# A change to a kernel

A Trainium2 kernel in raw Bass. Each change is traced through the code before it is run; then its result is given, and at the end why.

## The inputs

The reference program's inputs, by name, type and shape:

~~~text
x: float32 [16, 128, 1024]
ctx_4096: float32 [16, 128, 1024]
mask_SxS2_bk0: bool [128, 128]
L0_xattn_w_q: float32 [1024, 1024]
L0_xattn_w_k: float32 [256, 1024]
L0_xattn_w_v: float32 [256, 1024]
L0_xattn_w_out: float32 [1024, 1024]
L0_ffn_w12: float32 [2048, 1024]
L0_ffn_b12: float32 [2048]
L0_ffn_w3: float32 [1024, 1024]
L0_ffn_b3: float32 [1024]
~~~

## The kernel

This version passes the check below. Parts that the changes do not touch are left out, as marked.

~~~python
from contextlib import ExitStack
import concourse.bass as bass
from concourse import mybir
F32 = mybir.dt.float32
F16 = mybir.dt.float16
BF16 = mybir.dt.bfloat16
U32 = mybir.dt.uint32
U8 = mybir.dt.uint8
ALU = mybir.AluOpType
ACT = mybir.ActivationFunctionType
AX_X = mybir.AxisListType.X
RMAX = bass.bass_isa.ReduceOp.max
P = 128
D = 1024
KC = D // P
SEQ = 128
HEADS, GROUPS, DH = 32, 8, 32
HPG = HEADS // GROUPS
KV = GROUPS * DH
TOK = 16 * SEQ
U = 2
AB = U * SEQ
NB = TOK // AB
FB = 512
NF = TOK // FB
FT = FB // P
M = D
MC = M // P
HALF = 512
EPS = 1e-5
VW = DH + 2
EXPONENT = 0x7F800000
MASKED = -(2.0 ** 100)
XN_SCALE = 2.0 ** 8
W_SCALE = 2.0 ** 13
Q_FACTOR = 2.0 ** -13 * DH ** -0.5
KV_FACTOR = 2.0 ** -20
C_SCORE = 2.0 ** -14
C_OUT = 2.0 ** -19
C_HID = 2.0 ** -21
C_FFN = 2.0 ** -26
NDMA_STACK = 12
def xattn_ffn(nc, x, ctx_t, mask, wq_t, wk_t, wv_t, wo_t, w12_t, b12_t, w3_t, b3_row, out):
    x_blocks = x.rearrange("(b u p) d -> b p u d", b=NB, p=P)
    x1_dram = nc.dram_tensor("x1_scratch", (TOK, D), F32, kind="Internal").ap()
# ... lines 46 to 48 left out
    def at(blocks, i):
        return blocks[bass.ds(i, 1)].rearrange("o p u d -> (o p) u d")
    with ExitStack() as stack:
        def sb(name, shape, dt):
            return stack.enter_context(nc.sbuf_tensor(name, shape, dt))
        def sem(name):
            return stack.enter_context(nc.semaphore(name))
# ... lines 56 to 59 left out
        def carve(arena, at_, n, dt=F16):
            w = n * (2 if dt is F32 else 1)
            v = arena[:, at_:at_ + w]
            return (v.bitcast(dt) if dt is F32 else v), at_ + w
# ... lines 64 to 119 left out
        NW = GROUPS + 2 + 4 + MC + 4
        NSCALE = NW - (MC - 1)
        CH_Q, CH_K, CH_V, CH_O = 0, GROUPS, GROUPS + 1, GROUPS + 2
# ... lines 123 to 137 left out
        c_out = sb("c_out", [P, 4], F32)
        ctx_exp_kept = sb("ctx_exp_kept", [P, 1], F32)
        w12_part = sb("w12_part", [P, 1], F32)
        c_hid = sb("c_hid", [P, 1], F32)
        c_hid_inv = sb("c_hid_inv", [P, 1], F32)
        hid_scale = sb("hid_scale", [P, 1], F32)
        c_ffn = sb("c_ffn", [P, 4], F32)
        bound = sb("bound", [P, 8], F32)
        row_max = sb("row_max", [P, 4, U * HPG], F32)
        neg_max = sb("neg_max", [P, 4, U * HPG], F32)
        inv_sum = sb("inv_sum", [P, U * HPG], F32)
        stats = sb("stats", [P, 2, 6], F32)
        moments = sb("moments", [P, 2, 2], F32)
        var_scaled = sb("var_scaled", [P, 2], F32)
        rstd = sb("rstd", [P, 2], F32)
        minus_half = sb("minus_half", [P, 1], F32)
        bank = [stack.enter_context(nc.psum_tensor(f"bank{i}", [P, HALF], F32)) for i in range(8)]
        B_SCORE, B_TURN, B_AV, B_ATTN_T, B_DENSE = bank[0:2], bank[2:4], bank[4], bank[5], bank[6:8]
        B_FFN = bank[4:8]
        B_XT = bank[0:4]
        s_mask, s_b12, s_b3 = sem("mask_loaded"), sem("b12_loaded"), sem("b3_loaded")
        s_wload = [sem(f"weights_loaded_{i}") for i in range(8)]
        s_wload += [sem(f"weights_loaded_{i}") if i in (11, 14, 15) else None for i in range(8, 16)]
        s_wlook, s_w12max, s_w12init = sem("w12_looked_at"), sem("w12_max_step"), sem("w12_max_init")
        s_wmax, s_wtop, s_wscale = sem("w_max_done"), sem("w_top_done"), sem("w_scale_done")
        s_whi, s_wready = sem("w_hi_done"), sem("w_ready")
        s_wscaled, s_wpool = sem("w_scaled_on_pool"), sem("w_ready_on_pool")
        s_ident, s_vinit, s_maskadd = sem("ident_done"), sem("v_init_done"), sem("mask_add_done")
        s_xfirst = sem("first_row_tile_loaded")
        s_xload, s_ctxload, s_xres = sem("x_loaded"), sem("ctx_loaded"), sem("x_res_loaded")
        s_ctxmax, s_ctxtop, s_ctxscale, s_ctx = sem("ctx_max_done"), sem("ctx_top_done"), sem("ctx_scale_done"), sem("ctx_ready")
        s_ctxhi = sem("ctx_hi_done")
        s_norm, s_stat, s_var, s_rstd = sem("norm_done"), sem("stats_done"), sem("var_done"), sem("rstd_done")
        s_xt, s_xthi, s_xn = sem("x_turned"), sem("xn_hi_done"), sem("xn_ready")
        s_dense, s_dhi, s_dread = sem("dense_done"), sem("dense_hi_done"), sem("dense_read")
        s_qst = [sem("q_stack_loaded_0"), sem("q_stack_loaded_1")]
        s_kst = sem("k_stack_loaded")
        s_score, s_sread, s_neg, s_prob = sem("score_done"), sem("score_read"), sem("neg_max_done"), sem("prob_done")
        s_pt, s_pthi, s_ptread = sem("prob_turned"), sem("prob_t_hi_done"), sem("prob_t_ready")
        s_av, s_inv, s_avread = sem("av_done"), sem("inv_sum_done"), sem("attn_ready")
        s_ot, s_othi, s_otread = sem("attn_turned"), sem("attn_t_hi_done"), sem("attn_t_ready")
        s_cout, s_x1 = sem("c_out_done"), sem("x1_stored")
        s_chain, s_alone = sem("vector_chain"), sem("waits_alone")
        s_const, s_const3 = sem("ffn_consts_done"), sem("ffn_out_consts_done")
        s_scales, s_ctxstep = sem("block_scales_done"), sem("ctx_step_done")
        s_bmax, s_btop = sem("b_max_done"), sem("b_top_done")
        s_yload, s_yres, s_yresb = sem("y_loaded"), sem("y_res_loaded"), sem("y_res_with_b3")
        s_yt, s_ythi, s_yn = sem("y_turned"), sem("yn_hi_done"), sem("yn_ready")
        s_h, s_silu, s_gated, s_hhi, s_hid = sem("h_done"), sem("silu_done"), sem("gated_done"), sem("hid_hi_done"), sem("hid_ready")
        s_y, s_yread, s_out = sem("y_done"), sem("ffn_bank_read"), sem("out_stored")
        block = stack.enter_context(nc.Block())
        def dense0(t):
            return 0 if isinstance(t, int) and t == 0 else 16 * t - 4
        Q, K, V = 0, 1, 2
        ORDER_FIRST = [(Q, m) for m in range(GROUPS)] + [(K, 0), (K, 1), (V, 0), (V, 1)]
        ORDER = [(Q, 0), (Q, 1), (Q, 2), (Q, 3), (Q, 4), (Q, 5), (K, 0), (Q, 6), (Q, 7), (K, 1), (V, 0), (V, 1)]
        K_AT, V_AT = (5, 7), (9, 10)
        def number(t, kind, i):
            return (ORDER_FIRST if isinstance(t, int) and t == 0 else ORDER).index((kind, i))
        def dense_bank(t, kind, i):
            return B_DENSE[number(t, kind, i) % 2]
        STEPS = GROUPS + 4
        CTX_SCALE_AT = 1
        ROWS_AT, ROWS_AT_END = GROUPS, 6
        def alone(engine):
            engine.sem_inc(s_alone, 1)
        chunks = []
        for m in range(GROUPS):
            chunks.append((CH_Q + m, wq_t[m], m, 1, wq[:, 0, m], wq[:, 1, m]))
        chunks.append((CH_K, wk_t, 0, 2, wk[:, 0], wk[:, 1]))
        chunks.append((CH_V, wv_t, 2, 2, wv[:, 0], wv[:, 1]))
        for k in range(4):
            quarter = [wo[:, k // 2, part, :, 256 * (k % 2):256 * (k % 2) + 256] for part in range(2)]
            chunks.append((CH_O + k, wo_t[k], 2 * (k % 2), 2, quarter[0], quarter[1]))
        for m in range(MC):
            slot = (0, 2, 8 + 3, 0, 2, 8 + 6, 8 + 7, 0)[m]
            chunks.append((CH_12 + m, w12_t[m], slot, 2 if slot < 8 else 1, w12[:, m, 0], w12[:, m, 1]))
        for k in range(4):
            quarter = [w3[:, k // 2, part, :, 256 * (k % 2):256 * (k % 2) + 256] for part in range(2)]
            chunks.append((CH_3 + k, w3_t[k], 2 * (k % 2), 2, quarter[0], quarter[1]))
        last_user, w_arrival, loads = [None] * 16, [], [0] * 16
        for n, (_, _, slot, width, _, _) in enumerate(chunks):
            free_after = [last_user[s] for s in range(slot, slot + width) if last_user[s] is not None]
            for s in range(slot, slot + width):
                last_user[s] = n
            loads[slot] += 16
            w_arrival.append((free_after, loads[slot]))
        def stage(n):
            _, _, slot, width, _, _ = chunks[n]
            if slot >= 8:
                return arena_in[:, 4096 * (slot - 8):4096 * (slot - 7)].bitcast(F32)
            if slot >= 4:
                return score[:, slot - 4, :, :].rearrange("p u n -> p (u n)")
            return wstage[:, slot * 1024:(slot + width) * 1024]
        def scale_of(n):
            return n if n <= CH_12 else CH_12 if n < CH_3 else n - (MC - 1)
        def col(n):
            return slice(scale_of(n), scale_of(n) + 1)
        W_OUT_AT = {GROUPS: CH_O + 1, GROUPS + 2: CH_O + 2, STEPS: CH_O + 3}
        W_OUT_SUM_AT = {GROUPS + 1: CH_O + 2, GROUPS + 3: CH_O + 3}
        W12_AT = {GROUPS + 1: CH_12, GROUPS + 2: CH_12 + 1, STEPS: CH_12 + 2}
        W12_ON_POOL = (CH_12 + 2, CH_12 + 4, CH_12 + 6)
        W12_AT_END = {0: CH_12 + 3, 1: CH_12 + 4, 2: CH_12 + 5, 3: CH_12 + 6, STEPS: CH_12 + 7}
        def ready(n):
            if n in W12_ON_POOL:
                return s_wpool, W12_ON_POOL.index(n) + 1
            return s_wready, sum(k not in W12_ON_POOL for k in range(n + 1))
        def split_in(t):
            if isinstance(t, int) and t == 1:
                return W_OUT_AT
            if isinstance(t, int) and t == NB - 1:
                return W12_AT
            if isinstance(t, int) and t == NB:
                return W12_AT_END
            return {}
        def rows_dst(t):
            if isinstance(t, int) and t >= NB:
                return yn[:, :, :, AB * (t - NB):AB * (t - NB) + AB]
            return xn
        @block.sync
        def _(sp):
            def load_chunk(n):
                for last in sorted(set(w_arrival[n][0])):
                    sp.wait_ge(*ready(last))
                if n == CH_12 + 2:
                    sp.wait_ge(s_dense, dense0(NB - 1) + number(NB - 1, Q, GROUPS - 1) + 1)
                if n in (CH_12 + 5, CH_12 + 6):
                    sp.wait_ge(s_dense, dense0(NB - 1) + GROUPS + 4)
                sp.dma_start(stage(n), chunks[n][1]).then_inc(s_wload[chunks[n][2]], 16)
            def load_ctx(t):
                sp.wait_ge(s_ctx, 4 * t)
                alone(sp)
                sp.dma_start(ctx_in[:, :], ctx_t[bass.ds(t, 1)].rearrange("o p n -> (o p) n")).then_inc(s_ctxload, 16)
            def stack_q(t, half):
                sp.wait_ge(s_dread, dense0(t) + number(t, Q, 4 * half + 3) + 1)
                for j in range(HPG):
                    for r, part in ((0, 0), (1, 1), (2, 0)):
                        sp.dma_start(q_stack[DH * r:DH * r + DH, 4 * half:4 * half + 4, j, :],
                                     q_part[DH * j:DH * j + DH, half, part]).then_inc(s_qst[half], 16)
            def stack_k(t):
                sp.wait_ge(s_dread, dense0(t) + number(t, K, 1) + 1)
                for g in range(4):
                    for r, part in ((0, 0), (1, 0), (2, 1)):
                        sp.dma_start(k_stack[DH * r:DH * r + DH, :, g, :],
                                     k_part[DH * g:DH * g + DH, part]).then_inc(s_kst, 16)
            def load_x(t):
                sp.wait_ge(s_xt, 4 * t)
                alone(sp)
                rows = at(x1_blocks, t - NB) if isinstance(t, int) and t >= NB else at(x_blocks, t)
                sp.dma_start(x_in, rows).then_inc(s_xload, 16)
            def store_x1(t):
                sp.wait_ge(s_dread, dense0(t + 1) if not (isinstance(t, int) and t == NB) else dense0(t) + 4)
                alone(sp)
                sp.dma_start(at(x1_blocks, t - 1), x_res).then_inc(s_x1, 16)
                if not (isinstance(t, int) and t == NB):
                    sp.wait_ge(s_x1, 16 * t)
                    alone(sp)
                    sp.dma_start(x_res, at(x_blocks, t)).then_inc(s_xres, 16)
            def iteration(t, early=(), late=(), tail=()):
                load_x(t + 1)
                for n in early:
                    load_chunk(n)
                for half in range(2):
                    sp.wait_ge(s_score, 16 * (t - 1) + 8 * half + 8)
                    alone(sp)
                    stack_q(t, half)
                    if half == 0 and not (isinstance(t, int) and t == NB - 1):
                        load_ctx(t + 1)
                for n in late:
                    load_chunk(n)
                sp.wait_ge(s_score, 16 * t)
                alone(sp)
                stack_k(t)
                for n in tail:
                    load_chunk(n)
            sp.dma_start(x_in[:, 0], x_blocks[0, :, 0]).then_inc(s_xfirst, 16)
            sp.dma_start(x_in[:, 1], x_blocks[0, :, 1]).then_inc(s_xload, 16)
            load_chunk(0)
            load_chunk(1)
            sp.dma_start(mask_u8[:, :], mask).then_inc(s_mask, 16)
            load_chunk(2)
            load_chunk(3)
            sp.dma_start(ctx_in[:, :], ctx_t[0]).then_inc(s_ctxload, 16)
            for n in range(4, GROUPS):
                load_chunk(n)
            load_x(1)
            load_chunk(CH_K)
            load_chunk(CH_V)
            stack_q(0, 0)
            load_chunk(CH_O)
            load_chunk(CH_O + 1)
            stack_q(0, 1)
            stack_k(0)
            load_ctx(1)
            sp.dma_start(x_res, at(x_blocks, 0)).then_inc(s_xres, 16)
            sp.dma_start(b12[:, :], b12_t).then_inc(s_b12, 16)
# ... lines 334 to 372 left out
            sp.dma_start(b3_all, b3_row.broadcast_to([P, D])).then_inc(s_b3, 16)
            sp.wait_ge(s_dense, dense0(NB) + 4)
            sp.dma_start(y_res, at(x1_ffn, 0)).then_inc(s_yres, 16)
            ffn_block(0, True)
# ... lines 377 to 380 left out
        def _(pool):
            def top(n):
                pool.wait_ge(s_wmax, scale_of(n) + 1)
                pool.partition_all_reduce(w_top[:, col(n)], w_max[:, col(n)], P, RMAX).then_inc(s_wtop, 1)
            def chunk_lo(n):
                _, _, _, _, hi, lo = chunks[n]
                i = W12_ON_POOL.index(n)
                src = stage(n)
                pool.wait_ge(s_whi, n + 1)
                pool.tensor_tensor(src, src, w_scale[:, col(n)].broadcast_to([P, src.shape[1]]), ALU.mult)\
                    .then_inc(s_wscaled, 1)
                pool.wait_ge(s_wscaled, i + 1)
                pool.tensor_tensor(lo, src.rearrange("p (c o) -> p c o", c=KC), hi, ALU.subtract)\
                    .then_inc(s_wpool, 1)
            def root(n, r):
                pool.wait_ge(s_var, n + 1)
                pool.tensor_tensor(rstd[:, r:r + 1], var_scaled[:, r:r + 1], minus_half[:, :], ALU.pow)\
                    .then_inc(s_rstd, 1)
            def top_ctx(t):
                pool.wait_ge(s_ctxmax, t + 1)
                alone(pool)
                pool.partition_all_reduce(ctx_top[:, :], ctx_max[:, :], P, RMAX).then_inc(s_ctxtop, 1)
            def split_ctx(t, k):
# ... lines 404 to 406 left out
                if k == 0:
                    pool.wait_ge(s_ctxscale, t + 1)
                    if not (isinstance(t, int) and t == 0):
                        pool.wait_ge(s_dense, dense0(t))
                pool.tensor_tensor(hi, ctx_in[:, cols], spread, ALU.mult).then_inc(s_ctxhi, 1)
                pool.wait_ge(s_ctxhi, 8 * t + 2 * k + 1)
# ... lines 413 to 460 left out
            def ffn_block(f, prefetch):
                for u in range(FT):
                    if isinstance(f, int) and f == 0:
                        top(CH_3 + u)
                    if prefetch:
                        root(2 * NB + FT * (f + 1) + u, u % 2)
                pool.wait_ge(s_yres, 16 * f + 16)
                for u in range(FT):
                    ins = pool.tensor_tensor(y_res[:, u], y_res[:, u], b3_all, ALU.add)
                ins.then_inc(s_yresb, 1)
# ... lines 471 to 475 left out
        def _(act):
            w12_free = {CH_12: number(NB - 1, Q, GROUPS - 1) + 1, CH_12 + 5: number(NB - 1, K, 1) + 1,
                        CH_12 + 6: GROUPS + 4}
            def high(n):
                _, _, slot, _, hi, _ = chunks[n]
                act.wait_ge(s_wload[slot], w_arrival[n][1])
                act.wait_ge(s_wscale, scale_of(n) + 1)
                if n in (CH_12 + 3, CH_12 + 6, CH_12 + 7):
                    act.wait_ge(*ready(n - 1))
                if n in w12_free:
                    act.wait_ge(s_dense, dense0(NB - 1) + w12_free[n])
                if n == CH_3:
                    act.wait_ge(s_dense, dense0(NB) + 4)
                act.activation(hi, stage(n).rearrange("p (c o) -> p c o", c=KC), ACT.Copy,
                               scale=w_scale[:, col(n)]).then_inc(s_whi, 1)
            def chunk_sum(n):
                _, _, slot, _, hi, _ = chunks[n]
                act.wait_ge(s_wload[slot], w_arrival[n][1])
                act.activation(hi.bitcast(BF16), stage(n).rearrange("p (c o) -> p c o", c=KC), ACT.Abs,
                               accum_out=w_max[:, col(n)]).then_inc(s_wmax, 1)
            def turned_hi(t):
                for q in range(4):
                    u, h = q // 2, q % 2
                    act.wait_ge(s_xt, 4 * t + q + 1)
                    if q == 0 and isinstance(t, int) and t == NB:
                        for r in range(2):
                            act.wait_ge(s_qst[r], 16 * NDMA_STACK * NB)
                    if q == 0 and not (isinstance(t, int) and t in (0, NB + 1)):
                        act.wait_ge(s_dense, dense0(t - 1) + number(t - 1, Q, GROUPS - 1) + 1)
                    act.activation(rows_dst(t)[:, 0, 4 * h:4 * h + 4, P * u:P * u + P],
                                   B_XT[q][:, :].rearrange("p (c n) -> p c n", c=4), ACT.Copy).then_inc(s_xthi, 1)
            def q_hi(t, m):
                if m % 4 == 0 and not (isinstance(t, int) and t == 0):
                    act.wait_ge(s_qst[m // 4], 16 * NDMA_STACK * t)
                act.wait_ge(s_dense, dense0(t) + number(t, Q, m) + 1)
                act.activation(q_part[:, m // 4, 0, m % 4], dense_bank(t, Q, m)[:, 0:AB], ACT.Copy,
                               scale=Q_FACTOR).then_inc(s_dhi, 1)
            def k_hi(t, b):
                if b == 0 and not (isinstance(t, int) and t == 0):
                    act.wait_ge(s_kst, 16 * NDMA_STACK * t)
                act.wait_ge(s_dense, dense0(t) + number(t, K, b) + 1)
                act.activation(k_part[:, 0, b], dense_bank(t, K, b)[:, 0:AB], ACT.Copy, scale=KV_FACTOR).then_inc(s_dhi, 1)
            def v_hi(t, u, attend):
                if u == 0 and attend:
                    act.wait_ge(s_av, 8 * t)
                act.wait_ge(s_dense, dense0(t) + GROUPS + 2 + u + 1)
                act.activation(v_aug[:, 0, u, :, 0:DH], B_DENSE[u][:, 0:KV].rearrange("p (g w) -> p g w", g=GROUPS),
                               ACT.Copy, scale=KV_FACTOR).then_inc(s_dhi, 1)
            def exps(a, m, u):
                act.wait_ge(s_neg, 8 * a + m + 1)
                for j in range(HPG):
                    s = score[:, m % 4, u, SEQ * j:SEQ * j + SEQ]
                    ins = act.activation(s, s, ACT.Exp, bias=neg_max[:, m % 4, HPG * u + j:HPG * u + j + 1],
                                         scale=c_score[:, m:m + 1])
                ins.then_inc(s_prob, 1)
            def prob_hi(a, m):
                for u in range(U):
                    if u == 0 and m >= 2:
                        act.wait_ge(s_av, 8 * a + m - 1)
                    act.wait_ge(s_pt, 16 * a + 2 * m + u + 1)
                    act.activation(prob_t[:, m % 2, 0, u], B_TURN[u][:, :], ACT.Copy).then_inc(s_pthi, 1)
            def attn_hi(t, m):
                a = t - 1
                act.wait_ge(s_ot, 8 * a + m + 1)
                if m == 0:
                    act.wait_ge(s_dense, dense0(t))
                act.activation(attn_t[:, 0, m], B_ATTN_T[:, 0:AB], ACT.Copy).then_inc(s_othi, 1)
            def iteration(t, project, attend):
                a = t - 1
                split = split_in(t)
                for s in range(STEPS):
                    if attend and 1 <= s <= GROUPS:
                        exps(a, s - 1, 0)
                    if attend and 2 <= s < GROUPS + 2:
                        prob_hi(a, s - 2)
                    if s in split:
                        high(split[s])
                    if attend and 4 <= s:
                        attn_hi(t, s - 4)
                    if project and 1 <= s <= GROUPS:
                        q_hi(t, s - 1)
                    if attend and 1 <= s <= GROUPS:
                        exps(a, s - 1, 1)
                    if project and s - 1 in K_AT:
                        k_hi(t, K_AT.index(s - 1))
                    if isinstance(t, int) and t == 1 and s in W_OUT_SUM_AT:
                        chunk_sum(W_OUT_SUM_AT[s])
                if project:
                    v_hi(t, 0, attend)
                    v_hi(t, 1, attend)
                turned_hi(t + 1)
                if STEPS in split:
                    high(split[STEPS])
            chunk_sum(0)
            chunk_sum(1)
            high(0)
            turned_hi(0)
            for m in range(GROUPS + 2):
                if m + 2 < CH_O:
                    chunk_sum(m + 2)
                if m + 1 < CH_O:
                    high(m + 1)
                if 1 <= m <= GROUPS:
                    q_hi(0, m - 1)
            chunk_sum(CH_O)
            k_hi(0, 0)
            high(CH_O)
            k_hi(0, 1)
            chunk_sum(CH_O + 1)
            act.wait_ge(s_vinit, 3)
            for u in range(U):
                v_hi(0, u, False)
            turned_hi(1)
            iteration(1, True, True)
            with act.Fori(2, NB - 1) as t:
                iteration(t, True, True)
            iteration(NB - 1, True, True)
            iteration(NB, False, True)
            def y_hi(f):
                for q in range(8):
                    act.wait_ge(s_yt, 8 * (f - 1) + q + 1)
                    if q == 0:
                        act.wait_ge(s_h, 16 * f)
                    act.activation(yn[:, 0, 4 * (q % 2):4 * (q % 2) + 4, P * (q // 2):P * (q // 2) + P],
                                   B_XT[q % 4][:, :].rearrange("p (c n) -> p c n", c=4), ACT.Copy).then_inc(s_ythi, 1)
            def ffn_block(f, prefetch):
                for m in range(MC):
                    if isinstance(f, int) and f == 0 and 2 <= m < 6:
                        high(CH_3 + m - 2)
                    act.wait_ge(s_h, 16 * f + 2 * m + 1)
                    if m >= 2:
                        act.wait_ge(s_gated, 8 * f + m - 1)
                    act.activation(silu[:, m % 2], B_FFN[2 * (m % 2)][:, :], ACT.Silu, bias=b12[:, m:m + 1],
                                   scale=c_hid[:, 0:1]).then_inc(s_silu, 1)
                    act.wait_ge(s_gated, 8 * f + m + 1)
                    act.activation(hid[:, 0, m], gated[:, m % 2], ACT.Copy, scale=hid_scale[:, 0:1]).then_inc(s_hhi, 1)
                if prefetch:
                    y_hi(f + 1)
            act.wait_ge(s_const, 1)
            act.wait_ge(s_b12, 16)
# ... lines 616 to 620 left out
        def _(pe):
            def product(dst, lhs, rhs, before=None):
                for c in range(KC):
                    if before:
                        before(c)
                    for n, (a, b) in enumerate(((0, 0), (0, 1), (1, 0))):
                        ins = pe.matmul(dst, lhs(a, c), rhs(b, c), start=(c == 0 and n == 0),
                                        stop=(c == KC - 1 and n == 2))
                return ins
            def dense(t, k, dst, lhs, rhs):
                if not (isinstance(t, int) and t == 0 and k < 2):
                    pe.wait_ge(s_dread, dense0(t) + k - 1)
                product(dst, lhs, rhs).then_inc(s_dense, 1)
            def q_proj(t, m):
                if isinstance(t, int) and t == 0:
                    pe.wait_ge(*ready(CH_Q + m))
                if m == 0:
                    pe.wait_ge(s_xn, 4 * t + 4)
                dense(t, number(t, Q, m), dense_bank(t, Q, m)[:, 0:AB], lambda s, c: wq[:, s, m, c], lambda s, c: xn[:, s, c])
            def k_proj(t, b):
                if b == 0:
                    pe.wait_ge(s_ctx, 4 * t + 4)
                    if isinstance(t, int) and t == 0:
                        pe.wait_ge(*ready(CH_K))
                dense(t, number(t, K, b), dense_bank(t, K, b)[:, 0:AB], lambda s, c: wk[:, s, c, P * b:P * b + P],
                      lambda s, c: ctx[:, s, c])
            def v_proj(t, u):
                if isinstance(t, int) and t == 0:
                    pe.wait_ge(*ready(CH_V))
                dense(t, GROUPS + 2 + u, B_DENSE[u][:, 0:KV], lambda s, c: ctx[:, s, c, P * u:P * u + P],
                      lambda s, c: wv[:, s, c])
            def scores(t, m):
                a = t - 1
                if m == 0:
                    pe.wait_ge(s_kst, 16 * NDMA_STACK * t)
                    pe.wait_ge(s_xn, 4 * t + 4)
                if m % 4 == 0:
                    pe.wait_ge(s_qst[m // 4], 16 * NDMA_STACK * t)
                for u in range(U):
                    if m >= 1:
                        pe.wait_ge(s_sread, 16 * a + 2 * m + u - 1)
                    for j in range(HPG):
                        ins = pe.matmul(B_SCORE[u][:, SEQ * j:SEQ * j + SEQ],
                                        q_stack[0:3 * DH, m, j, SEQ * u:SEQ * u + SEQ],
                                        k_stack[0:3 * DH, m // 4, m % 4, SEQ * u:SEQ * u + SEQ], start=True, stop=True)
                    ins.then_inc(s_score, 1)
            def turn_prob(a, m):
                for u in range(U):
                    pe.wait_ge(s_prob, 16 * a + 2 * m + u + 1)
                    if m >= 1:
                        pe.wait_ge(s_ptread, 16 * a + 2 * m + u - 1)
                    for j in range(HPG):
                        ins = pe.transpose(B_TURN[u][:, SEQ * j:SEQ * j + SEQ],
                                           score[:, m % 4, u, SEQ * j:SEQ * j + SEQ], ident[:, :])
                    ins.then_inc(s_pt, 1)
            def weigh(t, m):
                a = t - 1
                if m == 0:
                    pe.wait_ge(s_dread, dense0(t))
                else:
                    pe.wait_ge(s_avread, 8 * a + m)
                pe.wait_ge(s_ptread, 16 * a + 2 * m + 2)
                for u in range(U):
                    for j in range(HPG):
                        dst = B_AV[:, VW * (HPG * u + j):VW * (HPG * u + j) + VW]
                        for n, (p, v) in enumerate(((0, 0), (0, 1), (1, 0))):
                            ins = pe.matmul(dst, prob_t[:, m % 2, p, u, SEQ * j:SEQ * j + SEQ], v_aug[:, v, u, m],
                                            start=(n == 0), stop=(n == 2))
                ins.then_inc(s_av, 1)
            def turn_attn(a, m):
                pe.wait_ge(s_avread, 8 * a + m + 1)
                if m >= 1:
                    pe.wait_ge(s_otread, 8 * a + m)
                for u in range(U):
                    ins = pe.transpose(B_ATTN_T[:, P * u:P * u + P], attn[:, m % 2, P * u:P * u + P], ident[:, :])
                ins.then_inc(s_ot, 1)
            def turn_x(t, attend):
                for q in range(4):
                    u, h = q // 2, q % 2
                    if h == 0:
                        pe.wait_ge(s_norm, 2 * t + u + 1)
                    if attend and q == 0:
                        pe.wait_ge(s_sread, 16 * (t - 1))
                    if attend and q == 2:
                        pe.wait_ge(s_ptread, 16 * (t - 1))
                    for c in range(4):
                        ins = pe.transpose(B_XT[q][:, P * c:P * c + P],
                                           x_in[:, u, P * (4 * h + c):P * (4 * h + c) + P], ident[:, :])
                    ins.then_inc(s_xt, 1)
            def out_proj(t, q, k):
                a = t - 1
                h, u = q // 2, q % 2
                if q == 0:
                    pe.wait_ge(s_otread, 8 * a + 8)
                if isinstance(t, int) and t == 1 and u == 0:
                    pe.wait_ge(*ready(CH_O + 2 * h + 1))
                dense(t, k, B_DENSE[q % 2][:, :], lambda s, c: attn_t[:, s, c, P * u:P * u + P],
                      lambda s, c: wo[:, h, s, c])
            def iteration(t, project, attend):
                a = t - 1
                for s in range(STEPS):
                    if not project and s < 4:
                        out_proj(t - 1, s, 12 + s)
                    if attend and s < GROUPS:
                        scores(t, s)
                    if attend and 2 <= s < GROUPS + 2:
                        turn_prob(a, s - 2)
                    if attend and 3 <= s < GROUPS + 3:
                        weigh(t, s - 3)
                    if attend and 4 <= s:
                        turn_attn(a, s - 4)
                    if project:
                        if s < GROUPS:
                            q_proj(t, s)
                        if s in K_AT:
                            k_proj(t, K_AT.index(s))
                        if s in V_AT:
                            v_proj(t, V_AT.index(s))
                turn_x(t + 1, attend)
                if not (isinstance(t, int) and t == NB - 1):
                    for q in range(4):
                        out_proj(t, q, 12 + q if project else q)
            pe.wait_ge(s_ident, 2)
            turn_x(0, False)
            pe.wait_ge(s_vinit, 3)
            for s in range(GROUPS):
                q_proj(0, s)
            for b in range(2):
                k_proj(0, b)
            for u in range(U):
                v_proj(0, u)
            turn_x(1, False)
            iteration(1, True, True)
            with pe.Fori(2, NB - 1) as t:
                iteration(t, True, True)
            iteration(NB - 1, True, True)
            iteration(NB, False, True)
            def turn_y(f, half):
                for q in range(4 * half, 4 * half + 4):
                    u, h = q // 2, q % 2
                    if h == 0:
                        pe.wait_ge(s_norm, 2 * NB + FT * f + u + 1)
                    if q >= 4:
                        pe.wait_ge(s_yn, 8 * (f - 1) + q - 3)
                    for c in range(4):
                        ins = pe.transpose(B_XT[q % 4][:, P * c:P * c + P],
                                           y_in[:, u, P * (4 * h + c):P * (4 * h + c) + P], ident[:, :])
                    ins.then_inc(s_yt, 1)
            def ffn_block(f, prefetch):
                start = isinstance(f, int) and f == 0
                if start:
                    pe.wait_ge(s_xn, 4 * (NB + 2))
                else:
                    pe.wait_ge(s_yn, 8 * f)
                for m in range(MC):
                    if start:
                        pe.wait_ge(*ready(CH_12 + m))
                        if m == 0:
                            pe.wait_ge(s_avread, 8 * NB)
                            pe.wait_ge(s_otread, 8 * NB)
                        elif m == 1:
                            pe.wait_ge(s_dread, dense0(NB) + 4)
                    elif m == 0:
                        pe.wait_ge(s_yread, 8 * f - 2)
                    elif m == 1:
                        pe.wait_ge(s_yread, 8 * f)
                    if m >= 2:
                        pe.wait_ge(s_gated, 8 * f + m - 1)
                    for k in range(2):
                        product(B_FFN[2 * (m % 2) + k][:, :], lambda s, c: w12[:, m, s, c, P * k:P * k + P],
                                lambda s, c: yn[:, s, c]).then_inc(s_h, 1)
# ... lines 792 to 800 left out
                    def last_hidden(c):
                        if q == 0 and c == KC - 1:
                            pe.wait_ge(s_hid, 8 * f + MC)
# ... lines 804 to 812 left out
        def _(dve):
            links = [0]
            def link(ins):
                ins.then_inc(s_chain, 1)
                links[0] += 1
                dve.wait_ge(s_chain, links[0])
            def chunk_max(n):
                slot = chunks[n][2]
                dve.wait_ge(s_wload[slot], w_arrival[n][1])
                dve.tensor_reduce(w_max[:, col(n)], stage(n), AX_X, ALU.max, apply_absolute_value=True)\
                   .then_inc(s_wmax, 1)
            def chunk_scale(n):
                c = col(n)
                dve.wait_ge(s_wtop, scale_of(n) + 1)
                link(dve.tensor_scalar(w_top[:, c], w_top[:, c], 2.0 ** -100, None, ALU.max))
                link(dve.tensor_scalar(w_exp[:, c].bitcast(U32), w_top[:, c].bitcast(U32), EXPONENT, None,
                                       ALU.bitwise_and))
                link(dve.reciprocal(w_inv[:, c], w_exp[:, c]))
                dve.tensor_scalar(w_scale[:, c], w_inv[:, c], W_SCALE, None, ALU.mult).then_inc(s_wscale, 1)
            def chunk_lo(n):
                _, _, _, _, hi, lo = chunks[n]
                dve.wait_ge(s_whi, n + 1)
                dve.scalar_tensor_tensor(out=lo, in0=stage(n).rearrange("p (c o) -> p c o", c=KC),
                                         scalar=w_scale[:, col(n)], in1=hi,
                                         op0=ALU.mult, op1=ALU.subtract).then_inc(s_wready, 1)
            def row_stats(row_tile, n, r):
                for h in range(2):
                    ins = dve.bn_stats(stats[:, h, :], row_tile[:, HALF * h:HALF * h + HALF])
                ins.then_inc(s_stat, 1)
                dve.wait_ge(s_stat, 2 * n + 1)
                alone(dve)
                dve.bn_aggr(moments[:, r], stats[:, :, :].rearrange("p a b -> p (a b)")).then_inc(s_stat, 1)
                dve.wait_ge(s_stat, 2 * n + 2)
                dve.tensor_scalar(var_scaled[:, r:r + 1], moments[:, r, 1:2], EPS,
                                  XN_SCALE ** -2, ALU.add, ALU.mult).then_inc(s_var, 1)
            def normalise(row_tile, n, r):
                dve.wait_ge(s_rstd, n + 1)
                dve.tensor_scalar(row_tile, row_tile, moments[:, r, 0:1], rstd[:, r:r + 1],
                                  ALU.subtract, ALU.mult).then_inc(s_norm, 1)
            def turned_lo(t):
                for q in range(4):
                    u, h = q // 2, q % 2
                    dve.wait_ge(s_xthi, 4 * t + q + 1)
                    dst = (slice(None), slice(4 * h, 4 * h + 4), slice(P * u, P * u + P))
                    dve.tensor_tensor(rows_dst(t)[:, 1][dst], B_XT[q][:, :].rearrange("p (c n) -> p c n", c=4),
                                      rows_dst(t)[:, 0][dst], ALU.subtract).then_inc(s_xn, 1)
            def low(dst, src, factor, hi, n_hi):
                dve.wait_ge(s_dhi, n_hi)
                dve.scalar_tensor_tensor(out=dst, in0=src, scalar=factor, in1=hi, op0=ALU.mult, op1=ALU.subtract)\
                   .then_inc(s_dread, 1)
            def q_lo(t, m):
                low(q_part[:, m // 4, 1, m % 4], dense_bank(t, Q, m)[:, 0:AB], Q_FACTOR,
                    q_part[:, m // 4, 0, m % 4], 12 * t + number(t, Q, m) + 1)
            def k_lo(t, b):
                low(k_part[:, 1, b], dense_bank(t, K, b)[:, 0:AB], KV_FACTOR, k_part[:, 0, b],
                    12 * t + number(t, K, b) + 1)
            def v_lo(t, u):
                low(v_aug[:, 1, u, :, 0:DH], B_DENSE[u][:, 0:KV].rearrange("p (g w) -> p g w", g=GROUPS), KV_FACTOR,
                    v_aug[:, 0, u, :, 0:DH], 12 * t + GROUPS + 2 + u + 1)
            def row_maxima(a, m):
                for u in range(U):
                    if u == 0 and m >= 4:
                        dve.wait_ge(s_pt, 16 * a + 2 * m - 6)
                    dve.wait_ge(s_score, 16 * a + 2 * m + u + 1)
                    alone(dve)
                    for j in range(HPG):
                        ins = dve.tensor_tensor_reduce(
                            score[:, m % 4, u, SEQ * j:SEQ * j + SEQ], B_SCORE[u][:, SEQ * j:SEQ * j + SEQ],
                            mask_add[:, :], 1.0, MASKED * 2, ALU.add, ALU.max,
                            row_max[:, m % 4, HPG * u + j:HPG * u + j + 1])
                    ins.then_inc(s_sread, 1)
                dve.wait_ge(s_sread, 16 * a + 2 * m + 2)
                dve.tensor_scalar(neg_max[:, m % 4, :], row_max[:, m % 4, :], c_neg[:, m:m + 1], None, ALU.mult)\
                   .then_inc(s_neg, 1)
            def prob_lo(a, m):
                for u in range(U):
                    dve.wait_ge(s_pthi, 16 * a + 2 * m + u + 1)
                    dve.tensor_tensor(prob_t[:, m % 2, 1, u], B_TURN[u][:, :], prob_t[:, m % 2, 0, u], ALU.subtract)\
                       .then_inc(s_ptread, 1)
            def divide(a, m):
                av = B_AV[:, 0:VW * U * HPG].rearrange("p (h w) -> p h w", w=VW)
                dve.wait_ge(s_av, 8 * a + m + 1)
                dve.reciprocal(inv_sum[:, :].rearrange("p (h o) -> p h o", o=1), av[:, :, DH:DH + 1]).then_inc(s_inv, 1)
                dve.wait_ge(s_inv, 8 * a + m + 1)
                if m >= 2:
                    dve.wait_ge(s_ot, 8 * a + m - 1)
                dve.tensor_tensor(attn[:, m % 2, :].rearrange("p (h w) -> p h w", w=DH), av[:, :, 0:DH],
                                  inv_sum[:, :].rearrange("p (h o) -> p h o", o=1).broadcast_to([P, U * HPG, DH]),
                                  ALU.mult).then_inc(s_avread, 1)
            def attn_lo(a, m):
                dve.wait_ge(s_othi, 8 * a + m + 1)
                dve.tensor_tensor(attn_t[:, 1, m], B_ATTN_T[:, 0:AB], attn_t[:, 0, m], ALU.subtract).then_inc(s_otread, 1)
# ... lines 905 to 919 left out
            def output_scales(t):
                dve.tensor_scalar(c_out[:, :], out_base[:, :], ctx_exp_kept[:, 0:1], None, ALU.mult)\
                   .then_inc(s_cout, 1)
                dve.wait_ge(s_cout, t)
            def residual(t, q, k):
                h, u = q // 2, q % 2
                if q == 0:
                    dve.wait_ge(s_xres, 16 * t)
                dve.wait_ge(s_dense, dense0(t) + k + 1)
                for n in range(2):
                    cols = x_res[:, u, HALF * h + 256 * n:HALF * h + 256 * n + 256]
                    ins = dve.scalar_tensor_tensor(out=cols, in0=B_DENSE[q % 2][:, 256 * n:256 * n + 256],
                                                   scalar=c_out[:, 2 * h + n:2 * h + n + 1], in1=cols,
                                                   op0=ALU.mult, op1=ALU.add)
                ins.then_inc(s_dread, 1)
            def block_scales(t):
                if isinstance(t, int) and t == NB:
                    dve.wait_ge(s_prob, 16 * (t - 1))
                else:
                    dve.wait_ge(s_dread, dense0(t))
                dve.tensor_scalar(c_score[:, :], score_base[:, :], ctx_exp[:, 0:1], None, ALU.mult)
                dve.tensor_scalar(c_neg[:, :], score_base[:, :], ctx_exp[:, 0:1], -1.0, ALU.mult, ALU.mult)
                dve.tensor_scalar(ctx_exp_kept[:, :], ctx_exp[:, :], 1.0, None, ALU.mult).then_inc(s_scales, 1)
                dve.wait_ge(s_scales, t)
            def ctx_max_of(t):
                dve.wait_ge(s_ctxload, 16 * t + 16)
                dve.tensor_reduce(ctx_max[:, :], ctx_in[:, :], AX_X, ALU.max, apply_absolute_value=True)\
                   .then_inc(s_ctxmax, 1)
            def ctx_scale_of(t):
                dve.wait_ge(s_ctxtop, t + 1)
                dve.tensor_scalar(ctx_top[:, :], ctx_top[:, :], 2.0 ** -100, None, ALU.max).then_inc(s_ctxstep, 1)
                dve.wait_ge(s_ctxstep, 3 * t + 1)
                dve.tensor_scalar(ctx_exp[:, :].bitcast(U32), ctx_top[:, :].bitcast(U32), EXPONENT, None,
                                  ALU.bitwise_and).then_inc(s_ctxstep, 1)
                dve.wait_ge(s_ctxstep, 3 * t + 2)
                dve.reciprocal(ctx_inv[:, :], ctx_exp[:, :]).then_inc(s_ctxstep, 1)
                dve.wait_ge(s_ctxstep, 3 * t + 3)
                dve.tensor_scalar(ctx_scale[:, :], ctx_inv[:, :], W_SCALE, None, ALU.mult).then_inc(s_ctxscale, 1)
            def look_at_w12(t):
                dve.wait_ge(s_wlook, 16 * (t - 1))
                dve.tensor_reduce(w12_part[:, :], wstage[:, :], AX_X, ALU.max, apply_absolute_value=True)\
                   .then_inc(s_w12max, 1)
                dve.wait_ge(s_w12max, 2 * t - 3)
                top12 = w_max[:, col(CH_12)]
                dve.tensor_tensor(top12, top12, w12_part[:, :], ALU.max).then_inc(s_w12max, 1)
            def iteration(t, project, attend):
                a = t - 1
                split = split_in(t)
                if isinstance(t, int) and t == NB - 1:
                    dve.wait_ge(s_w12max, 2 * (NB - 3))
                    dve.sem_inc(s_wmax, 1)
                if not project:
                    output_scales(t - 1)
                if attend:
                    block_scales(t)
                for s in range(STEPS):
                    if attend and s < GROUPS:
                        row_maxima(a, s)
                    if s in split and split[s] < CH_12:
                        chunk_scale(split[s])
                    if s == 0 and isinstance(t, int) and t == 1:
                        ctx_max_of(t)
                    if project and s == CTX_SCALE_AT:
                        ctx_scale_of(t)
                    if not project and s < 4:
                        residual(t - 1, s, 12 + s)
                    if attend and 2 <= s < GROUPS + 2:
                        prob_lo(a, s - 2)
                    if attend and 3 <= s < GROUPS + 3:
                        divide(a, s - 3)
                    if attend and 4 <= s:
                        attn_lo(a, s - 4)
                    if project and 1 <= s <= GROUPS:
                        q_lo(t, s - 1)
                    if project and s - 1 in K_AT:
                        k_lo(t, K_AT.index(s - 1))
                    r0 = ROWS_AT if project else ROWS_AT_END
                    if s == r0:
                        dve.wait_ge(s_xload, 16 * t + 32)
                    if s in (r0, r0 + 1):
                        row_stats(x_in[:, s - r0], 2 * t + 2 + s - r0, s - r0)
                    if s in (r0 + 1, r0 + 2):
                        normalise(x_in[:, s - r0 - 1], 2 * t + 1 + s - r0, s - r0 - 1)
                    if s in split and split[s] not in W12_ON_POOL:
                        chunk_lo(split[s])
                    if s == 5 and isinstance(t, int) and t == NB - 1:
                        chunk_scale(CH_12)
                if project:
                    v_lo(t, 0)
                    v_lo(t, 1)
                turned_lo(t + 1)
                if STEPS in split:
                    if split[STEPS] < CH_12:
                        chunk_scale(split[STEPS])
                    if split[STEPS] not in W12_ON_POOL:
                        chunk_lo(split[STEPS])
                if isinstance(t, int) and t == 1:
                    link(dve.tensor_scalar(out_base[:, :], w_exp[:, CH_O:CH_O + 4], w_exp[:, CH_V:CH_V + 1], C_OUT,
                                           ALU.mult, ALU.mult))
                if not project:
                    ffn_factors()
                if not (isinstance(t, int) and t == NB - 1):
                    output_scales(t)
                    for q in range(4):
                        residual(t, q, 12 + q if project else q)
                        if q == 0 and project:
                            ctx_max_of(t + 1)
                        if q == 1 and not isinstance(t, int):
                            look_at_w12(t)
            dve.wait_ge(s_xfirst, 16)
            row_stats(x_in[:, 0], 0, 0)
            dve.wait_ge(s_xload, 16)
            row_stats(x_in[:, 1], 1, 1)
            for u in range(U):
                normalise(x_in[:, u], u, u)
            chunk_scale(0)
            chunk_lo(0)
            turned_lo(0)
            for m in range(GROUPS + 2):
                if m == 2:
                    ctx_max_of(0)
                if m + 1 < CH_O:
                    chunk_scale(m + 1)
                if m == 3:
                    ctx_scale_of(0)
                if 2 <= m < GROUPS:
                    q_lo(0, m - 2)
                if m:
                    chunk_lo(m)
                if m >= GROUPS:
                    q_lo(0, m - 2)
            dve.wait_ge(s_xload, 32)
            row_stats(x_in[:, 0], 2, 0)
            k_lo(0, 0)
            chunk_scale(CH_O)
            row_stats(x_in[:, 1], 3, 1)
            k_lo(0, 1)
            chunk_lo(CH_O)
            normalise(x_in[:, 0], 2, 0)
# ... lines 1059 to 1071 left out
            dve.wait_ge(s_b12, 16)
            dve.tensor_reduce(bound[:, 1:2], b12[:, :], AX_X, ALU.max, apply_absolute_value=True).then_inc(s_bmax, 1)
            iteration(NB, False, True)
            def y_stats(f, u):
                if u == 0:
                    dve.wait_ge(s_yload, 16 * f)
                row_stats(y_in[:, u], 2 * NB + FT * f + u, u % 2)
            def y_norm(f, u):
                normalise(y_in[:, u], 2 * NB + FT * f + u, u % 2)
            def y_lo(f):
                for q in range(8):
                    dve.wait_ge(s_ythi, 8 * (f - 1) + q + 1)
                    dst = (slice(None), slice(4 * (q % 2), 4 * (q % 2) + 4), slice(P * (q // 2), P * (q // 2) + P))
                    dve.tensor_tensor(yn[:, 1][dst], B_XT[q % 4][:, :].rearrange("p (c n) -> p c n", c=4),
                                      yn[:, 0][dst], ALU.subtract).then_inc(s_yn, 1)
# ... lines 1087 to 1127 left out
_OUT = (16, 128, 1024)
def kernel(x, ctx_4096, mask_SxS2_bk0, L0_xattn_w_q, L0_xattn_w_k, L0_xattn_w_v, L0_xattn_w_out, L0_ffn_w12,
# ... lines 1130 to 1133 left out
    def cols(w, n):
        w = np.asarray(w)
        return np.ascontiguousarray(w.reshape(w.shape[0] // n, n, KC, P).transpose(0, 3, 2, 1))\
            .reshape(w.shape[0] // n, P, KC * n)
# ... lines 1138 to 1153 left out
    args = [nc.dram_tensor(name, a.shape, mybir.dt.from_np(a.dtype), kind="ExternalInput").ap()
            for name, a in arrays.items()]
    out = nc.dram_tensor("out", (TOK, D), F32, kind="ExternalOutput").ap()
# ... lines 1157 to 1160 left out
~~~

## The check

Each version is built for the chip and then run in the instruction-level simulator with its race detector on. The run must end, and the outputs must be finite and agree with the reference within bounds. A version can fail by a data race, a semaphore race, a deadlock, NaN or inf, wrong values, a read of memory that it has not written, or a refusal by the build. The simulator fills memory that was never written with NaN and refuses most reads of bytes that still belong to an earlier tile. The race detector takes semaphore waits and drains, with what follows from them, as order. Queue order serves between TensorE's matmuls and transposes, except in the row-tile case below; on another engine it does not order a compute instruction's write after an earlier compute instruction's read, whatever the distance. It also counts as data races, when nothing orders them, two engines on one PSUM bank and 32-partition quadrant, reads included; two matmuls from different row tiles of one tiling mode into one bank and quadrant; and two Pool instructions in which different Q7 cores both read or both write the same 16 partitions, the cores being counted from each operand's start partition. A wait on an engine's compute instruction covers its earlier compute instructions. Most reads of SBUF or PSUM bytes last written under another tensor's name are refused, padding included.

## Change 1, to the kernel above

~~~diff
--- before.py
+++ after.py
@@ -190,8 +190,8 @@
             return 0 if isinstance(t, int) and t == 0 else 16 * t - 4
         Q, K, V = 0, 1, 2
         ORDER_FIRST = [(Q, m) for m in range(GROUPS)] + [(K, 0), (K, 1), (V, 0), (V, 1)]
-        ORDER = [(Q, 0), (Q, 1), (Q, 2), (Q, 3), (Q, 4), (Q, 5), (K, 0), (Q, 6), (Q, 7), (K, 1), (V, 0), (V, 1)]
-        K_AT, V_AT = (5, 7), (9, 10)
+        ORDER = [(Q, 0), (Q, 1), (Q, 2), (Q, 3), (K, 0), (Q, 4), (Q, 5), (Q, 6), (Q, 7), (K, 1), (V, 0), (V, 1)]
+        K_AT, V_AT = (4, 8), (9,10)
         def number(t, kind, i):
             return (ORDER_FIRST if isinstance(t, int) and t == 0 else ORDER).index((kind, i))
         def dense_bank(t, kind, i):
@@ -275,7 +275,7 @@
                         sp.dma_start(q_stack[DH * r:DH * r + DH, 4 * half:4 * half + 4, j, :],
                                      q_part[DH * j:DH * j + DH, half, part]).then_inc(s_qst[half], 16)
             def stack_k(t):
-                sp.wait_ge(s_dread, dense0(t) + number(t, K, 1) + 1)
+                sp.wait_ge(s_dread, dense0(t) + max(number(t, K, 1), number(t, Q, 7)) + 1)
                 for g in range(4):
                     for r, part in ((0, 0), (1, 0), (2, 1)):
                         sp.dma_start(k_stack[DH * r:DH * r + DH, :, g, :],
@@ -546,14 +546,14 @@
                 for s in range(STEPS):
                     if attend and 1 <= s <= GROUPS:
                         exps(a, s - 1, 0)
+                    if project and 1 <= s <= GROUPS:
+                        q_hi(t, s - 1)
                     if attend and 2 <= s < GROUPS + 2:
                         prob_hi(a, s - 2)
                     if s in split:
                         high(split[s])
                     if attend and 4 <= s:
                         attn_hi(t, s - 4)
-                    if project and 1 <= s <= GROUPS:
-                        q_hi(t, s - 1)
                     if attend and 1 <= s <= GROUPS:
                         exps(a, s - 1, 1)
                     if project and s - 1 in K_AT:
@@ -723,6 +723,8 @@
                         out_proj(t - 1, s, 12 + s)
                     if attend and s < GROUPS:
                         scores(t, s)
+                    if project and s in K_AT:
+                        k_proj(t, K_AT.index(s))
                     if attend and 2 <= s < GROUPS + 2:
                         turn_prob(a, s - 2)
                     if attend and 3 <= s < GROUPS + 3:
@@ -732,8 +734,6 @@
                     if project:
                         if s < GROUPS:
                             q_proj(t, s)
-                        if s in K_AT:
-                            k_proj(t, K_AT.index(s))
                         if s in V_AT:
                             v_proj(t, V_AT.index(s))
                 turn_x(t + 1, attend)
@@ -975,6 +975,8 @@
                 for s in range(STEPS):
                     if attend and s < GROUPS:
                         row_maxima(a, s)
+                    if project and 1 <= s <= GROUPS:
+                        q_lo(t, s - 1)
                     if s in split and split[s] < CH_12:
                         chunk_scale(split[s])
                     if s == 0 and isinstance(t, int) and t == 1:
@@ -989,8 +991,6 @@
                         divide(a, s - 3)
                     if attend and 4 <= s:
                         attn_lo(a, s - 4)
-                    if project and 1 <= s <= GROUPS:
-                        q_lo(t, s - 1)
                     if project and s - 1 in K_AT:
                         k_lo(t, K_AT.index(s - 1))
                     r0 = ROWS_AT if project else ROWS_AT_END
~~~

### Trace

1. Hunks, in order.
 - `ORDER`, `K_AT`: K0 becomes number 4, Q4..Q7 become 5..8, K1 stays 9 and V0, V1 stay 10, 11. The bank is `number % 2` of `B_DENSE` (bank6, bank7). `K_AT` becomes (4, 8).
 - `stack_k`: its `s_dread` wait takes the max over K1 and Q7.
 - ACT `iteration`: `q_hi` moves ahead of `prob_hi`, `high`, `attn_hi` (`s_dense`, `s_dhi`, `q_part`).
 - PE `iteration`: `k_proj` moves up, right after `scores`.
 - DVE `iteration`: `q_lo` moves to right after `row_maxima` (`s_dhi`, `s_dread`).

2. PE order against `ORDER`. At s=0..3: Q0..Q3. At s=4 `k_proj` 0 comes first, then `q_proj(t, 4)`. At s=5, 6, 7: Q5, Q6, Q7. At s=8: K1; at s=9, 10: V0, V1. The PE sequence is Q0-Q3, K0, Q4-Q7, K1, V0, V1, equal to `ORDER`. `s_dense` counts therefore name the right products.

3. `stack_k`. For t=0, `ORDER_FIRST` gives K1=9, Q7=7; for t>=1, K1=9, Q7=8. The max is 9 in both, so the wait stays dense0+10. That hunk changes no count.

4. ACT order. `k_hi` runs under `if project and s - 1 in K_AT`, so K0 at s=5 and K1 at s=9. `q_hi(t, s - 1)` runs earlier in the same step, so at s=5 ACT does Q4 first, then K0. `ORDER` has K0 (4) before Q4 (5). In the old code `K_AT` 5 put K0 at s=6 after Q5, matching the old order. For K1 at s=9, Q7 was done at s=8, which matches.
 Does ACT read a product too soon? `q_hi(4)` waits `s_dense` dense0+6, `k_hi(0)` waits dense0+5. Each covers its own product, so ACT's reads are sound.

5. DVE order. At s=5: `row_maxima(a, 5)`, `q_lo(t, 4)`, `prob_lo(a, 3)`, `divide(a, 2)`, `attn_lo(a, 1)`, then `k_lo(t, 0)`. `q_lo(4)` waits `s_dhi` 12t+6; ACT's fifth increment is Q4 and its sixth is K0, so this holds until `k_hi(0)` is done too. `k_lo(0)` waits 12t+5, already met. Both high parts are written before they are read.

6. Can that longer hold in `q_lo(4)` deadlock? Before `k_hi(0)` at s=5 ACT needs:
 - `prob_hi(a, 3)`: `s_pt` up to 16a+8, from `turn_prob(3)` at PE s=5, which needs `s_ptread` 16a+6 = `prob_lo(2)`, at DVE s=4.
 - `attn_hi(t, 1)`: `s_ot` 8a+2, whose transpose needs `s_avread` 8a+2 (`divide(1)`, DVE s=4) and `s_otread` 8a+1 (`attn_lo(0)`, DVE s=4).
 - `exps(a, 4, 1)`: `s_neg` 8a+5 from `row_maxima(4)`, DVE s=4.
 None needs a DVE instruction after `q_lo(4)`, so the step goes forward.

7. Now the bank release. PE waits `pe.wait_ge(s_dread, dense0(t) + k - 1)`. Take t=1, dense0=12.
 - K0, k=4, bank6: wait 15, i.e. Q0..Q2 read. Sound.
 - Q4, k=5, bank7: wait 16, Q3 read. Sound.
 - Q5, k=6, `6 % 2` = 0, so bank6: wait 17. This is meant to say K0 (number 4) has left bank6.
 On DVE the fifth increment of the block now comes from `q_lo(4)`, which reads bank7. `k_lo(0)`, reading bank6 through `in0=src`, gives the sixth. So `s_dread` reaches 17 with `k_lo(0)` not yet issued.

8. Does any other wait put Q5 after `k_lo(0)`? PE at s=5 before `q_proj(5)`: `scores(5)` waits `s_sread` from `row_maxima(4)`; `turn_prob(3)`, `weigh(t, 2)` and `turn_attn(a, 1)` wait `s_ptread` 16a+6, `s_avread` 8a+2, `s_otread` 8a+1, all DVE s=4 results. `q_proj(5)` itself adds only `s_dread` 17. Nothing reaches `k_lo(0)`, which still sits behind `prob_lo(3)`, `divide(2)` and `attn_lo(1)`. So PE writes bank6, partitions 0-127, columns 0-255, unordered with DVE's read of the same bytes. The Trainium skill's PSUM page says the hardware does not arbitrate such an access.

9. Remaining places. Q6 (k=7) waits 18, after both reads. Q7 (k=8) waits 19 and K1 (k=9) waits 20, with DVE order again equal to `ORDER`. `stack_q` half 0 needs Q3 (dense0+4) and half 1 needs Q7 (dense0+9); both counts match. `k_proj` 0 at s=4 waits `s_ctx` 4t+4; `split_ctx` is partly left out, so its inner waits cannot be followed in full, but of the printed ones `s_ctxscale` (from DVE s=1) and `s_dense` dense0(t) are met earlier.

10. Weighing. The fault is the missing order between `q_proj(5)` and `k_lo(0)` on bank6, first met in iteration 1, step 5, and independent of schedule. K0's low part would likely be formed from Q5's sums, so wrong values would follow, but the race comes first. The forecast is a data race.

Verdict before the run: it fails with a data race (chance of passing: 3 in 100).

### Result

The version failed with a data race.

~~~text
PsumBankConflict: PSUM bank conflict (core 0): DVE READ(bank6) and the earlier PE WRITE(bank6) both use PSUM bank 6, partitions 0-31, and nothing orders them: the earlier instruction is PE instruction #630 and engine DVE is only synchronized with PE instructions through #620.
Prior Instruction I-2576 :  PE Matmult out=[dt.float32@bank6_set:[[512, 128], [1, 256]]] in=[dt.float16@arena_work_set+8960:[[32768, 128], [1, 256]], dt.float16@arena_in_set+5504:[[32768, 128], [1, 128]]] start_tensor_calc=False stop_tensor_calc=False tile_size=(128, 128) tile_position=(0, 0) 
Current Instruction I-7633 : DVE TensorScalarPtr wait:S[dense_hi_done]>=17 out=[dt.float16@k_part_set+512:[[1024, 128], [1, 256]]] in=[dt.float32@bank6_set:[[512, 128], [1, 256]], 0.00000095367431640625, dt.float16@k_part_set:[[1024, 128], [1, 256]]] op0=AluOpType.mult reverse0=False op1=AluOpType.subtract reverse1=False apply_transpose=False is_tensor_scalar_addr=False is_scalar_tensor_tensor=True is_tensor_tensor_scan=False negate_second_output=False  update:S[dense_read]++1
~~~

## Trying a fix

Steps 7 and 8 found this: DVE's bank6 read waiting `dense_hi_done` 17 is `k_lo(0)` at t=1, and PE #630, past #620, belongs to Q5. The repair must consume K0 before Q4 on both ACT and DVE, matching `ORDER`, because both `s_dhi` and `s_dread` are counts.

~~~diff
--- before.py
+++ after.py
@@ -547,4 +547,6 @@
                     if attend and 1 <= s <= GROUPS:
                         exps(a, s - 1, 0)
+                    if project and s - 1 in K_AT:
+                        k_hi(t, K_AT.index(s - 1))
                     if project and 1 <= s <= GROUPS:
                         q_hi(t, s - 1)
@@ -557,6 +559,4 @@
                     if attend and 1 <= s <= GROUPS:
                         exps(a, s - 1, 1)
-                    if project and s - 1 in K_AT:
-                        k_hi(t, K_AT.index(s - 1))
                     if isinstance(t, int) and t == 1 and s in W_OUT_SUM_AT:
                         chunk_sum(W_OUT_SUM_AT[s])
@@ -976,4 +976,6 @@
                     if attend and s < GROUPS:
                         row_maxima(a, s)
+                    if project and s - 1 in K_AT:
+                        k_lo(t, K_AT.index(s - 1))
                     if project and 1 <= s <= GROUPS:
                         q_lo(t, s - 1)
@@ -992,6 +994,4 @@
                     if attend and 4 <= s:
                         attn_lo(a, s - 4)
-                    if project and s - 1 in K_AT:
-                        k_lo(t, K_AT.index(s - 1))
                     r0 = ROWS_AT if project else ROWS_AT_END
                     if s == r0:
~~~

ACT and DVE now take Q0-Q3, K0, Q4-Q7, K1, as PE does, so `s_dread` 17 at t=1 means `k_lo(0)` has finished and Q5 may overwrite bank6. `k_hi(0)` needs only K0 from PE step 4, and `k_lo(0)` only that high part, so no cycle appears. K1 moves earlier within step 9, with its counts unchanged. The left-out Pool lines around `s_ctx` remain a small deadlock risk. Chance of passing: 91 in 100.

The patched version passed the check.

The run confirms that the patched order passes the whole check; it was not run on a chip. The patch cures the fault and keeps every part of the change. K1's move within step 9 was not tested alone. "The repair must consume K0 before Q4" is too strong: renumbering K0 after Q4, in PE too, could also agree. "`k_hi(0)` needs only K0" omits `act.wait_ge(s_kst, 16 * NDMA_STACK * t)`.

## Why change 1 failed

A count releases a product's bank only if the increments counted cover that product's read; at `s_dread` 17 in iteration 1 `k_lo(0)` was not covered. This comes from the code, where `dense` waits for a number of `s_dread` increments and not for a named product. In the kernel before the change, `k_proj` followed `q_proj` in its step, as `k_lo` followed `q_lo`.

On a chip the result could be wrong too (not run): the Trainium skill's PSUM page says such accesses are not arbitrated and colliding reads mostly return wrong data; a late read would also take Q5's sums.

The trace in hindsight. Steps 7 and 8 decided it and hold. Of the waits before `q_proj(5)`, recounted, `scores(5)` needs `s_sread` 16a+10, `turn_prob(3)` needs `s_ptread` 16a+6, and `turn_attn(a, 1)` needs `s_otread` 8a+1.

Step 4 had already listed ACT's order against `ORDER` and rightly found its reads sound; the same mismatch on DVE is what broke the release. The passing run of the patched version settles what step 9 had to leave open about `split_ctx` for that version: no deadlock arose. No second fault showed.

To carry over. When products are renumbered in a shared order table and one semaphore count releases reused buffers, list the issue order on the producer and on each consumer within every step, and check that the increment of the product the wait means is among the first N; the order within those N is free.
